# A change to a kernel

A Trainium2 kernel in raw Bass. Each change is traced through the code before it is run; then its result is given, and at the end why.

## The inputs

From the reference program:

~~~python
kernel_name = 'mk_conv_seq_d2_conv_nhwc256_r2_77eefb'
~~~

The reference program's inputs, by name, type and shape:

~~~text
x: float32 [2, 128, 128, 128]
L0_conv_n1_g: float32 [128]
L0_conv_n1_b: float32 [128]
L0_conv_n2_g: float32 [128]
L0_conv_n2_b: float32 [128]
L0_conv_w1: float32 [2, 8, 16, 16]
L0_conv_b1: float32 [2, 8, 16]
L0_conv_w2: float32 [2, 8, 16, 16]
L0_conv_b2: float32 [2, 8, 16]
L0_conv_mw1: float32 [128, 512]
L0_conv_mb1: float32 [512]
L0_conv_mw2: float32 [512, 128]
L0_conv_mb2: float32 [128]
L1_conv_n1_g: float32 [128]
L1_conv_n1_b: float32 [128]
L1_conv_n2_g: float32 [128]
L1_conv_n2_b: float32 [128]
L1_conv_w1: float32 [2, 8, 16, 16]
L1_conv_b1: float32 [2, 8, 16]
L1_conv_w2: float32 [2, 8, 16, 16]
L1_conv_b2: float32 [2, 8, 16]
L1_conv_mw1: float32 [128, 512]
L1_conv_mb1: float32 [512]
L1_conv_mw2: float32 [512, 128]
L1_conv_mb2: float32 [128]
~~~

## The kernel

This version passes the check below. Parts that the changes do not touch are left out, as marked.

~~~python
from contextlib import ExitStack
import numpy as np
import concourse.bass as bass
from concourse import mybir
F32 = mybir.dt.float32
F32R = mybir.dt.float32r
I32 = mybir.dt.int32
ALU = mybir.AluOpType
ACT = mybir.ActivationFunctionType
P = 128
IMAGES, LAYERS = 2, 2
H = W = C = 128
HALF = C // 2
BLOCK = 16
QUART = HALF // 2
BLOCKS = QUART // BLOCK
LATENT = 4 * C
CHUNKS = LATENT // P
KWS = W // 2
# ... lines 20 to 22 left out
GROUP = 4
CGROUPS = C // GROUP
BATCHES = KWS // GROUP
UNITS = 2 * BATCHES + 2
LN_EPS = 1e-5
LAM = 0.01
DC = float(np.sqrt(H * W))
THIRD = float(np.sqrt(3 / 8))
MAGIC = float(0x5F3759DF - 2 ** 22 - 2 ** 30)
STEPS = [(layer, image) for layer in range(LAYERS) for image in range(IMAGES)]
LAG = 2
PAIRS = TILES // 2
RS = PAIRS + 1
Z_POOL = TILES - 2
BATCH = (2, 4, 4, 5, 5, 5, 4, 3)
# ... lines 38 to 44 stand in the diff
R_DVE = 20
EARLY = 13
SOON = 24
V_DVE = SOON // 2 + 2
V_ACT = CGROUPS - V_DVE
R_POOL0 = TILES - R_DVE
ROW0_BATCH = 4
Z_DVE0 = TILES - sum(PRO_ACT) - sum(PRO_POOL)
SPEC_IN, VEC_IN = 16 * 13, 16 * 5
PAIRED = UNITS // 2
# ... lines 55 to 57 left out
HELD = TILES - 1
HELD_BANK = (6, 7, 0, 2)
def row_of():
    h = np.arange(P)
    h[:HALF], h[HALF] = np.arange(1, HALF + 1), 0
    return h
def dft_constants():
    n = np.arange(P, dtype=np.float64)
    h = row_of().astype(np.float64)
    turn = 2 * np.pi / P
    scale = 1 / np.sqrt(P)
    k = np.arange(EVEN, dtype=np.float64)
    cos = np.cos(turn * np.outer(n, k)) * scale
    sin = np.sin(turn * np.outer(n, k)) * scale
    fw = np.stack([cos[:, :KWS], -sin[:, :KWS]], 2)
    fw[:, 0, 1] = cos[:, KWS]
    fh = np.concatenate([np.cos(turn * np.outer(h, k)), np.sin(turn * np.outer(h, k[1:-1]))], 1) * scale
    k_of = np.concatenate([k, -k[1:-1]])
    ih = np.concatenate([np.cos(turn * np.outer(k_of, h[:HALF + 1])),
                         np.sin(turn * np.outer(k_of, -h[HALF + 1:]))], 1) * scale
    de = 2 * np.stack([cos, -sin], 2)[:, :KWS]
    do = 2 * np.stack([-sin, -cos], 2)[:, :KWS]
    for d in (de, do):
        d[:, 0, 0], d[:, 0, 1] = cos[:, 0], cos[:, KWS]
    reverse = (k_of[:, None] % P == -k_of[None] % P).astype(np.float64)
    block = (np.arange(P) % QUART) // BLOCK
# ... lines 84 to 90 stand in the diff
    def add(self, ins):
        ins.then_inc(self.sem, 1)
        self.n += 1
    def settle(self):
        at = self.base + self.n
        self.eng.wait_ge(self.sem, at if self.trip is None else self.trip * self.per + at)
    def enter(self, trip, per, first):
        self.base, self.n, self.trip, self.per = self.base + self.n - first * per, 0, trip, per
# ... lines 99 to 101 left out
def afno(nc, x, consts, params, out):
    ctx = ExitStack()
    with ctx:
        top = [(nc.sbuf_base + 63) // 64 * 64]
        def at(name, shape, offset, dtype=F32):
            return nc.alloc_sbuf_tensor_at(name, shape, dtype, offset=offset)
        def size(shape):
            return int(np.prod(shape[1:])) * 4
        def sb(name, shape, dtype=F32):
            offset = top[0]
            top[0] = (offset + size(shape) + 31) // 32 * 32
            return at(name, shape, offset, dtype)
        def sem(name):
            return ctx.enter_context(nc.semaphore(name))
        work_at = top[0]
        first = sb("first", [P, H, C])
# ... lines 118 to 120 left out
        for i in range(2):
            arena_at[i] = top[0]
            arena[i] = sb(f"arena{i}", [P, H, C])
        flat = [a[:, :, :].rearrange("p h c -> p (h c)") for a in arena]
        paired = [a.rearrange("p (t h e) -> p t h e", h=H, e=2) for a in flat]
        spectra = [a.rearrange("p (k a g b d) -> p k a g b d", a=2, g=2, b=2, d=QUART) for a in flat]
        columns_of = [a.rearrange("p (q c k) -> p q c k", q=2, c=HALF) for a in flat]
        def rows_of(s):
            return paired[s % 2]
        def spec_of(s):
            return spectra[(s + 1) % 2]
        def y_of(s):
            return columns_of[s % 2]
        def v_of(s):
            return paired[(s + 1) % 2]
        def resid_of(s):
# ... lines 137 to 144 stand in the diff
        vectors = sb("vectors", [P, 4, 2])
        b1v, dcbias = vectors[:, 2, :], vectors[:, 3, :]
        gain64, beta64 = ((vectors[:, i, 0:1], swapped[:, i, 1:2]) for i in range(2))
        b2rep = sb("b2rep", [P, 2, 2, HALF])
        b2cols = sb("b2cols", [P, 2, HALF, 2])
        betarow = sb("betarow", [P, C])
        gain1 = sb("gain1", [P, C])
        columns = sb("columns", [P, 2 + CHUNKS])
        gain2, beta2, mb1 = columns[:, 0:1], columns[:, 1:2], columns[:, 2:]
        mb1f = sb("mb1f", [P, LAYERS, CHUNKS])
        stats = sb("stats", [P, 2, 4 * ROWS, 3])
        rstd = sb("rstd", [P, 2, 4 * ROWS])
        var = sb("var", [P, 4 * ROWS])
        nt0 = sb("nt0", [P, 4 * ROWS])
        xout_at = top[0]
        xout = sb("xout", [P, 2, ROWS, C])
        assert top[0] <= nc.sbuf_usable_end, (top[0], nc.sbuf_usable_end)
# ... lines 162 to 168 stand in the diff
        yedge = at("yedge", [P, 2, 2, HALF, 2], o); o += size(yedge.shape)
        tedge = at("tedge", [P, 2, 2, C], o); o += size(tedge.shape)
        assert o <= work_at + EARLY * size([P, ROWS, C])
        o = work_at
        xnext = at("xnext", [P, 4, ROWS, C], o); o += size(xnext.shape)
        gz = at("gz", [P, 4, ROWS, C], o); o += size(gz.shape)
        hn = at("hn", [P, 2, ROWS, C], o); o += size(hn.shape)
        gel = at("gel", [P, 2, CHUNKS, TOK], o); o += size(gel.shape)
        hth = at("hth", [P, 2, TOK], o, F32R); o += size(hth.shape)
        htl = at("htl", [P, 2, TOK], o, F32R); o += size(htl.shape)
        mw1h = at("mw1h", [P, LAYERS, LATENT], o, F32R); o += size(mw1h.shape)
        mw1l = at("mw1l", [P, LAYERS, LATENT], o, F32R); o += size(mw1l.shape)
        mw2 = at("mw2", [P, LAYERS, CHUNKS, C], o); o += size(mw2.shape)
        hold = at("hold", [P, ROWS, C], o); o += size(hold.shape)
        mb2rep = at("mb2rep", [P, C], o); o += size(mb2rep.shape)
        xlast = at("xlast", [P, 2, ROWS, C], o); o += size(xlast.shape)
        shift = at("shift", [P, 2, 4 * ROWS], o); o += size(shift.shape)
        assert o <= work_end
        o = arena_at[1]
        pst = at("pst", [P, TILES * ROWS, 3], o); o += size(pst.shape)
        prs = at("prs", [P, TILES * ROWS], o); o += size(prs.shape)
        pnm = at("pnm", [P, TILES * ROWS], o); o += size(pnm.shape)
        pva = at("pva", [P, PB * ROWS], o); o += size(pva.shape)
        pn0 = at("pn0", [P, PB * ROWS], o); o += size(pn0.shape)
        ps = ctx.enter_context(nc.psum_tensor("ps", [P, 8, 512], F32))
        between = nc.dram_tensor("between", [IMAGES, H, W, C], F32).ap()
        aside = nc.dram_tensor("aside", [IMAGES, TILES, W, ROWS, C], F32).ap()
        cst_in, mask_in = sem("cst_in"), sem("mask_in")
        x_in = [sem(f"x_in{b}") for b in range(len(BATCH))]
        spec_in, gain_in, raw_in, mlp_in = sem("spec_in"), sem("gain_in"), sem("raw_in"), sem("mlp_in")
        vec_in = sem("vec_in")
        spec_built, dc_mm, spec_done = sem("spec_built"), sem("dc_mm"), sem("spec_done")
        st_pro, z_dve, z_act, z_pool, gz_done, r_done, r_dve = (
# ... lines 202 to 209 stand in the diff
        iw_mm, h2_done, rs_done = sem("iw_mm"), sem("h2_done"), sem("rs_done")
        iw_soon = sem("iw_soon")
        hn_done, t_mm, hi_out, lo_out = sem("hn_done"), sem("t_mm"), sem("hi_out"), sem("lo_out")
        f1_mm, gelu_out, f2_mm, x_out, mb2_done, z_new = (
            sem("f1_mm"), sem("gelu_out"), sem("f2_mm"), sem("x_out"), sem("mb2_done"), sem("z_new"))
        xn_in = [sem(f"xn_in{i}") for i in range(4)]
        x_st = [sem(f"x_st{i}") for i in range(2)]
        last_in, row0_in, row0_st = sem("last_in"), sem("row0_in"), sem("row0_st")
        early_st, late_st = sem("early_st"), sem("late_st")
        gz_st = [sem(f"gz_st{i}") for i in range(4)]
        resid_in = [sem(f"resid_in{i}") for i in range(3)]
        dve_own, pool_own = sem("dve_own"), sem("pool_own")
# ... lines 222 to 228 left out
        def transfers(sp, dram, tile, j, r, done, row0, store):
            last = isinstance(j, int) and 4 * j + r == TILES - 1
            h0 = tile_of(j, r) * ROWS + (1 if r % 2 == 0 or last else 0)
            whole = [(rows(dram, h0, ROWS - last), tile[:, 1:] if last else tile, done)]
            if last:
# ... lines 234 to 258 left out
        def place(c):
            return c % HALF, c // HALF
        def evict_a(copy, s, q, g, cg, r):
            dst = spec_of(s)[:, :, q, g ^ q, :, bass.ds(GROUP * cg, GROUP)]
            return copy(dst, ps[:, 2 + r].rearrange("p (i k r) -> p k r i", i=GROUP, r=2))
# ... lines 264 to 274 left out
        def evict_v(copy, s, cg, r):
            n = GROUP // 2
            return copy(v_of(s)[:, bass.ds(n * cg, n), :, :], ps[:, r].rearrange("p (t e h) -> p t h e", t=n, e=2))
        def load_weights(eng, p):
            for g in range(2):
                for r in range(2):
                    own_rows = slice(HALF * g + QUART * r, HALF * g + QUART * (r + 1))
                    turn = slice(None, None, -1 if r else 1)
                    for w, q0, q1, h in ((1, 0, 2, g), (0, 0, 1, g), (0, 1, 2, 1 - g)):
                        given_rows = slice(QUART * h, QUART * (h + 1))
                        eng.dma_start(wraw[own_rows, w, :, q0:q1], p["blocks"][given_rows, w, turn, q0:q1]).then_inc(
                            spec_in, 16)
            b2 = p["b2"].unsqueeze(0).to_broadcast([P, 2, 2, HALF])
            eng.dma_start(b2rep[:, :, :, :], b2).then_inc(spec_in, 16)
        @block.sync
        def _(sp):
            def load_vectors(layer):
                p = params[layer]
                halves = p["vectors"].rearrange("(r g i) v q -> g r i v q", r=2, g=2)
                for g in range(2):
                    own_rows = slice(HALF * g, HALF * (g + 1))
                    sp.dma_start(vectors[own_rows, 0:3, :], halves[g]).then_inc(vec_in, 16)
                    sp.dma_start(swapped[own_rows, :, :], halves[1 - g]).then_inc(vec_in, 16)
# ... lines 298 to 307 left out
            def load_first(b, a, n, h):
                sp.dma_start(first[:, a:a + n, :], rows(source[0], h, n)).then_inc(x_in[b], 16)
            at_row = [ROWS * sum(BATCH[:b]) for b in range(len(BATCH) + 1)]
            for b in range(len(BATCH)):
                lo, hi = at_row[b], at_row[b + 1]
                if lo <= HALF < hi:
                    load_first(b, lo, HALF - lo, lo + 1)
                    sp.dma_start(first[:, HALF, :], source[0][0]).then_inc(row0_in, 16)
                    load_first(b, HALF + 1, hi - HALF - 1, HALF + 1)
                else:
                    load_first(b, lo, hi - lo, lo + (lo < HALF))
            sp.dma_start(cst[:, :CONSTS - MASKS], consts[:, :CONSTS - MASKS]).then_inc(cst_in, 16)
# ... lines 320 to 324 left out
            for t in turns:
                if t < R_DVE:
                    sp.wait_ge(r_dve, t + 1)
                else:
                    sp.wait_ge(r_done, t - R_DVE + 1)
                sp.dma_start(aside[0, slot_of(t)], first[:, ROWS * t:ROWS * t + ROWS, :]).then_inc(
                    early_st if t < EARLY else late_st, 16)
            def put_aside(s, j, r):
                sp.wait_ge(r_done, R_POOL0 + TILES * s + 4 * j + r + 1)
                to = aside[(s + 1) % 2, bass.ds(4 * j + r, 1)].rearrange("t w h c -> w (t h) c")
                sp.dma_start(to, gz[:, r]).then_inc(gz_st[r], 16)
            for s, (layer, _) in enumerate(STEPS):
# ... lines 337 to 348 left out
                sp.wait_ge(y_done, (UNITS + 1) * (s + 1))
                if s % IMAGES == 0:
                    load_mlp(layer)
                if not last and STEPS[s + 1][0] != layer:
# ... lines 353 to 364 left out
                if not last:
# ... lines 366 to 374 left out
                if not last:
# ... lines 376 to 400 left out
        def _(pe):
            def dc_bias(n):
# ... lines 403 to 406 left out
                for q in range(2):
                    if q:
                        pe.wait_ge(dc_mm, 2 * n + 1)
                    for g in range(2):
                        rows_, cols = slice(HALF * g, HALF * g + QUART), slice(HALF * (g ^ q), HALF * (g ^ q) + HALF)
                        mm = pe.matmul(ps[cols, 7, q:q + 1], w1s[rows_, 0, q].rearrange("p r c -> p (r c)"),
                                       beta64[q][rows_], start=(q == 0), stop=True, skip_group_check=True)
                    mm.then_inc(dc_mm, 1)
# ... lines 415 to 421 left out
            def dft_w(s):
# ... lines 423 to 432 left out
                for cg in range(CGROUPS):
# ... lines 434 to 437 left out
                    for i in range(GROUP):
                        mm = pe.matmul(ps[:, 2 + cg % 4, P * i:P * i + P], rows_of(s)[:, (GROUP * cg + i) // 2, :, i % 2], FW,
                                       start=True, stop=True)
                    mm.then_inc(s1_mm, 1)
            def dft_h(s, n):
                g, q = spectrum_of(n), n % 2
                b = g // 2
                if g >= 2:
                    pe.wait_ge(g_out, 2 * BATCHES * s + g - 1)
                for i in range(GROUP):
                    mm = pe.matmul(ps[:, q, P * i:P * i + P],
                                   spec_of(s)[:, GROUP * b + i, q].rearrange("p g r c -> p (g r c)"), FH,
                                   start=True, stop=True)
                mm.then_inc(s2_mm, 1)
            def mix1(s, p):
                alone = p == 1
# ... lines 454 to 481 stand in the diff
                mm.then_inc(m1_mm, 2)
            def mix2(s, p):
                kws = 1 if p == 1 else GROUP
                if p >= 2:
                    pe.wait_ge(v_out, UNITS * s + 2 * p - 2)
                for q in range(2):
                    pe.wait_ge(o_out, UNITS * s + 2 * p + q + 1)
                    for i in range(kws):
                        for g in range(2):
                            own_rows = slice(HALF * g, HALF * (g + 1))
                            at_ = 2 * HALF * 2 * q + HALF * i
                            mm = pe.matmul(ps[:, 4 + 2 * (p % 2) + g, at_:at_ + HALF], osb[own_rows, q, i, :],
                                           w2s[own_rows, q].rearrange("p r c -> p (r c)"), start=True, stop=True)
                mm.then_inc(m2_mm, 2)
            def filter_(s):
# ... lines 497 to 499 left out
                dft_h(s, 0)
                for cg in (CGROUPS - 2, CGROUPS - 1):
                    evicted(s, cg)
                dft_h(s, 1)
                pe.wait_ge(spec_done, 1 + s // IMAGES)
                mix1(s, 0)
                for q in range(2):
                    dft_h(s, 4 + q)
                for p in range(PAIRED):
                    if p + 1 < PAIRED:
                        mix1(s, p + 1)
                    if p == EDGE_PAIR + 1:
                        pe.wait_ge(y_done, (UNITS + 1) * s + 2 * EDGE_PAIR + 2)
# ... lines 513 to 521 stand in the diff
                else:
                    pe.wait_ge(v_out, UNITS * s + UNITS - 2)
                    keep_warm(8, 6)
            def edges(s):
                pe.wait_ge(t_edge, s + 1)
                pe.wait_ge(v_out, UNITS * s + 2 * EDGE_PAIR)
                for i, m in enumerate((REVERSE, IDENT)):
                    mm = pe.matmul(ps[:, 6, 0:2 * C], m, tedge[:, i].rearrange("p k c -> p (k c)"),
                                   start=(i == 0), stop=(i == 1))
                mm.then_inc(x_mm, 1)
# ... lines 532 to 538 left out
            def first_pair(s, a, b):
# ... lines 540 to 545 left out
                t = slice(GROUP // 2 * a, GROUP // 2 * b)
                for bank, m, h0 in ((6, DE, 0), (7, DO, H - ROWS)):
                    dst = ps[:, bank - (2 if a else 0), 0:ROWS * GROUP * (b - a)]
                    mm = pe.matmul(dst, m, v_of(s)[:, t, h0:h0 + ROWS, :], start=True, stop=True)
                mm.then_inc(iw_soon if a == 0 else iw_mm, 1)
            def idft_h(s):
                pe.wait_ge(y_done, (UNITS + 1) * (s + 1) - 1)
                for cg in range(CGROUPS):
                    if cg == CGROUPS // 2:
                        pe.wait_ge(y_done, (UNITS + 1) * (s + 1))
                    if cg >= 4:
                        turned(s, cg - 4)
                    for i in range(GROUP):
                        ch, q = place(GROUP * cg + i)
                        mm = pe.matmul(ps[:, cg % 4, P * i:P * i + P],
                                       y_of(s)[:, q, ch, :], IH, start=True, stop=True)
                    mm.then_inc(ih_mm, 1)
                    if cg == SOON + 1:
                        first_pair(s, 0, SOON)
            def mlp_bias(s):
                pe.wait_ge(raw_in, RAW_IN * (s // IMAGES + 1))
                for m in range(CHUNKS):
                    mm = pe.matmul(ps[:, 3, m:m + 1], mw1raw[:, P * m:P * m + P], beta2[:, 0:1],
                                   start=(m == 0), stop=(m == CHUNKS - 1), skip_group_check=True)
                mm.then_inc(mlp_b_mm, 1)
            def idft_w(s, p):
                pe.wait_ge(h2_done, TILES * s + 2 * p)
                even = v_of(s)[:, :, bass.ds(p * ROWS, ROWS), :]
                odd = v_of(s)[:, :, bass.ds(p * -ROWS + (H - ROWS), ROWS), :]
                pe.matmul(ps[:, 6], DE, even, start=True, stop=True)
                if isinstance(p, int) and p == PAIRS - 1:
                    dst = ps[:, 7].rearrange("p (t h e) -> p t h e", h=ROWS, e=2)
                    pe.matmul(dst[:, :, 1:], DO, odd[:, :, 1:], start=True, stop=True, skip_group_check=True)
                    mm = pe.matmul(dst[:, :, 0], DE, odd[:, :, 0], start=False, stop=True, skip_group_check=True)
                else:
                    mm = pe.matmul(ps[:, 7], DO, odd, start=True, stop=True)
                mm.then_inc(iw_mm, 1)
            def turn(s, n, r):
# ... lines 584 to 586 left out
                for i in range(ROWS):
                    mm = pe.transpose(ps[:, 4 + r % 2, P * i:P * i + P], hn[:, r % 2, i, :], IDENT)
                mm.then_inc(t_mm, 1)
# ... lines 590 to 594 left out
            def fc1_held(s, m):
                if m == 0:
                    pe.wait_ge(lo_out, TILES * s)
                    pe.wait_ge(v_out, UNITS * s + UNITS - 2)
                products((s - 1) // IMAGES, HELD, m, ps[:, HELD_BANK[m]])
            def fc2_held(s):
                for m in range(CHUNKS):
                    pe.wait_ge(gelu_out, CHUNKS * (TILES * s - 1) + m + 1)
                    for i in range(ROWS):
                        mm = pe.matmul(ps[:, HELD % 2, P * i:P * i + P], gel[:, HELD % 2, m, P * i:P * i + P],
                                       mw2[:, (s - 1) // IMAGES, m, :], start=(m == 0 and i == 0), stop=(m == CHUNKS - 1),
                                       skip_group_check=True)
                mm.then_inc(f2_mm, 1)
# ... lines 608 to 613 left out
            def fc2(s, n, r, m):
# ... lines 615 to 617 left out
                for i in range(ROWS):
                    mm = pe.matmul(ps[:, r % 2, P * i:P * i + P], gel[:, r % 2, m, P * i:P * i + P], mw2[:, s // IMAGES, m, :],
                                   start=(m == 0 and i == 0), stop=(m == CHUNKS - 1), skip_group_check=True)
                if m == CHUNKS - 1:
                    mm.then_inc(f2_mm, 1)
# ... lines 623 to 674 left out
        @block.scalar
        def _(act):
            def a_out(s, q, g, j, r):
                act.wait_ge(s1_mm, CGROUPS * s + CGROUPS // 2 * q + CGROUPS // 4 * g + 4 * j + r + 1)
                evict_a(act.copy, s, q, g, 4 * j + r, r).then_inc(a_act, 1)
            def g_copy(s, n, q, first=False):
                act.wait_ge(s2_mm, 2 * BATCHES * s + spectrum_of(n) + 1)
# ... lines 682 to 700 stand in the diff
            def normal(s, j, r, part):
                n = 4 * j + r
                if part == 0:
                    act.wait_ge(rs_done, RS * s + 2 * j + r // 2 + 1)
                    if not (isinstance(j, int) and n < 2):
                        act.wait_ge(t_mm, TILES * s + n - 1)
                for i in (2 * part, 2 * part + 1):
                    row = resid_of(s)[:, bass.ds(ROWS * n + i, 1), :].rearrange("p h c -> p (h c)")
                    ins = act.activation(hn[:, r % 2, i, :], row, ACT.Identity,
                                         bias=shift[:, r // 2, r % 2 * ROWS + i:r % 2 * ROWS + i + 1],
                                         scale=rstd[:, r // 2, r % 2 * ROWS + i:r % 2 * ROWS + i + 1])
                if part:
                    ins.then_inc(hn_done, 1)
            def hi(s, n, r):
                act.wait_ge(t_mm, TILES * s + n + 1)
                act.copy(hth[:, r % 2, :], ps[:, 4 + r % 2]).then_inc(hi_out, 1)
            def gelu(s, n, r, m):
# ... lines 718 to 720 left out
                act.activation(gel[:, r % 2, m, :], ps[:, 2 + m % 2], ACT.Gelu, bias=mb1f[:, s // IMAGES, m:m + 1]).then_inc(
                    gelu_out, 1)
            def gelu_held(s, m):
# ... lines 724 to 726 left out
                act.activation(gel[:, HELD % 2, m, :], ps[:, HELD_BANK[m]], ACT.Gelu,
                               bias=mb1f[:, (s - 1) // IMAGES, m:m + 1]).then_inc(gelu_out, 1)
            act.dma_start(cst[:, CONSTS - MASKS:], consts[:, CONSTS - MASKS:]).then_inc(mask_in, 16)
            load_weights(act, params[0])
            for b in range(len(BATCH)):
                act.wait_ge(st_pro, b + 1)
                for t in range(sum(BATCH[:b + 1]) - PRO_ACT[b], sum(BATCH[:b + 1])):
                    for i in range(ROWS):
                        h = t * ROWS + i
                        ins = act.activation(zrow(0, h), pairs(first[:, h, :]), ACT.Identity,
                                             bias=pnm[:, h:h + 1], scale=prs[:, h:h + 1])
                    ins.then_inc(z_act, 1)
            for s in range(len(STEPS)):
# ... lines 740 to 745 left out
                            for r in ((0, 2) if s else range(4)):
                                a_out(s, q, g, j, r)
                if s:
                    for r in range(4):
                        act.wait_ge(gz_st[r], 16 * (TILES // 4) * s)
                else:
                    act.wait_ge(early_st, 16 * EARLY)
# ... lines 753 to 776 stand in the diff
                if s:
                    gelu_held(s, 0)
                    gelu_held(s, 1)
                act.wait_ge(y_done, (UNITS + 1) * (s + 1))
                with act.Fori(0, SOON // 4) as j:
                    for r in (0, 2):
                        v_out_(s, 4 * j + r, r)
# ... lines 784 to 817 left out
                for r in range(4):
                    tile(TILES // 4 - 1, r)
        @block.vector
        def _(dve):
            own = Chain(dve, dve_own)
            def scale_spectral(n):
                dve.wait_ge(dc_mm, 2 * (n + 1))
# ... lines 825 to 831 stand in the diff
                dve.nop().then_inc(spec_done, 1)
            def bn(buf, row, to):
                for i in range(ROWS - 2, -1, -2):
                    src = buf[:, bass.ds(row + i, 2), :].rearrange("p h c -> p c h")
                    ins = dve.bn_stats(to[:, i:i + 2, :].rearrange("p h k -> p (h k)"), src)
                return ins
            dve.nop().then_inc(x_out, X_CREDIT)
            def chain_step(b, k):
                n = ROWS * BATCH[b]
                own_rows = slice(ROWS * sum(BATCH[:b]), ROWS * sum(BATCH[:b]) + n)
                m2, v, y, t = pst[:, own_rows, 2], pva[:, 0:n], prs[:, own_rows], pn0[:, 0:n]
# ... lines 843 to 847 left out
                elif k == CHAIN - 1:
                    ins = dve.scalar_tensor_tensor(pnm[:, own_rows], pst[:, own_rows, 1], -1.0, y, ALU.mult, ALU.mult)
                    ins.then_inc(st_pro, 1)
# ... lines 851 to 862 left out
            for b in range(len(BATCH)):
# ... lines 864 to 867 left out
                for i in range(2 * BATCH[b]):
                    h = ROWS * t0 + 2 * i
                    src = first[:, h:h + 2, :].rearrange("p h c -> p c h")
                    ins = dve.bn_stats(pst[:, h:h + 2, :].rearrange("p h k -> p (h k)"), src)
                    if i == 2 * BATCH[b] - 1:
                        own.add(ins)
# ... lines 874 to 880 left out
            for b in range(len(BATCH)):
                t0 = sum(BATCH[:b])
                for t in range(t0 + PRO_POOL[b], t0 + BATCH[b] - PRO_ACT[b]):
                    for i in range(ROWS):
                        h = ROWS * t + i
                        ins = dve.tensor_scalar(zrow(0, h), pairs(first[:, h, :]), pst[:, h, 1:2], prs[:, h:h + 1],
                                                ALU.subtract, ALU.mult)
                    ins.then_inc(z_dve, 1)
# ... lines 889 to 892 left out
            def residual(t):
# ... lines 894 to 897 left out
                    dve.wait_ge(z_act, sum(PRO_ACT))
                    dve.wait_ge(z_pool, sum(PRO_POOL))
                    own.settle()
                else:
                    dve.wait_ge(r_dve, t)
                h = slice(ROWS * t, ROWS * t + ROWS)
                tmp = ps[:, 6].rearrange("p (h c) -> p h c", h=ROWS)
# ... lines 905 to 918 stand in the diff
                bias = b2cols[:, q].rearrange("p (g i) r -> p g i r", g=2).unsqueeze(3).to_broadcast([P, 2, QUART, kws, 2])
                at_ = GROUP * HALF * q
                src = ps[:, 4 + 2 * odd:6 + 2 * odd, at_:at_ + HALF * kws].rearrange(
                    "p g (j r i) -> p g i j r", j=kws, r=2)
                dve.tensor_tensor(v.rearrange("p (g i) j r -> p g i j r", g=2), src, bias, ALU.add).then_inc(v_out, 1)
                dve.wait_ge(v_out, UNITS * s + n + 1)
                own.add(dve.tensor_scalar(cl, v, -LAM, LAM, ALU.max, ALU.min))
                own.settle()
                if kws == 1 or isinstance(b, int) and b == 0:
                    edge = yedge[:, 0 if kws > 1 else 1, :, :, q].rearrange("p r c -> p c r")
                    ins = dve.tensor_tensor(edge, v[:, :, 0], cl[:, :, 0], ALU.subtract)
                    if kws == 1:
                        ins.then_inc(y_done, 1)
                        return
                    own.add(ins)
                    dst, v, cl = y_of(s)[:, q, :, 2:2 * GROUP], v[:, :, 1:], cl[:, :, 1:]
                else:
                    dst = y_of(s)[:, q, :, bass.ds(2 * GROUP * b, 2 * GROUP)]
                v, cl = (t.rearrange("p c j r -> p c (j r)") for t in (v, cl))
                dve.tensor_tensor(dst, v, cl, ALU.subtract).then_inc(y_done, 1)
            def edges(s):
                dve.wait_ge(y_done, (UNITS + 1) * s + 4)
# ... lines 941 to 944 left out
                for i, op in enumerate((ALU.add, ALU.subtract)):
                    ins = dve.tensor_tensor(tedge[:, i], yedge[:, :, 0].rearrange("p k c q -> p k (c q)"),
                                            yedge[:, :, 1].rearrange("p k c q -> p k (c q)"), op)
                ins.then_inc(t_edge, 1)
            def edges_out(s):
                dve.wait_ge(x_mm, s + 1)
                dst = y_of(s)[:, :, :, 0:2].rearrange("p q c r -> p r q c")
                src = ps[:, 6, 0:2 * C].rearrange("p (r c q) -> p r q c", r=2, q=2)
                for r in range(2):
                    ins = dve.tensor_scalar(dst[:, r], src[:, r], 0.5, None, ALU.mult)
                ins.then_inc(y_done, 1)
# ... lines 956 to 958 left out
            def split_weights(s):
# ... lines 960 to 963 left out
                dve.scalar_tensor_tensor(l, mw1raw[:, :], gain2[:, 0:1], h.bitcast(F32),
                                         ALU.mult, ALU.subtract).then_inc(mlp_w, 1)
# ... lines 966 to 968 left out
            def first_sums(s, a, b):
                t = slice(GROUP // 2 * a, GROUP // 2 * b)
                top, low = (by_row(resid_of(s)[:, ROWS * e:ROWS * e + ROWS, :])[:, :, t] for e in range(2))
                even, odd = (ps[:, bank - (2 if a else 0), 0:ROWS * GROUP * (b - a)].rearrange(
                    "p (t h e) -> p h t e", h=ROWS, e=2) for bank in (6, 7))
                return top, low, even, odd
            def h2_evens(s, a, b):
                top, low, even, _ = first_sums(s, a, b)
                own.add(dve.tensor_tensor(top, even, top, ALU.add))
                own.add(dve.tensor_tensor(low, even[:, ::-1], low, ALU.add))
            def h2_odds(s, a, b):
                top, low, _, odd = first_sums(s, a, b)
                own.add(dve.tensor_tensor(top, odd[:, ::-1], top, ALU.add))
                own.add(dve.tensor_tensor(low, low, odd, ALU.subtract))
            def h2(s, i, h):
                dve.wait_ge(iw_mm, PAIRS * s + 2 * i + h + 1)
                last = isinstance(i, int) and 2 * i + h == PAIRS - 1
                top, low = (by_row(resid_of(s)[:, bass.ds(ROWS * (4 * i + 2 * h + e), ROWS), :]) for e in range(2))
                even = ps[:, 6].rearrange("p (t h e) -> p h t e", h=ROWS, e=2)
                odd = ps[:, 7].rearrange("p (t h e) -> p h t e", h=ROWS, e=2)
                own.add(dve.tensor_tensor(top, even, top, ALU.add))
                if last:
                    dve.tensor_tensor(low[:, 0:1], odd[:, 0:1], low[:, 0:1], ALU.add)
                    own.add(dve.tensor_tensor(low[:, 1:], even[:, 2::-1], low[:, 1:], ALU.add))
                    own.settle()
                    dve.tensor_tensor(top[:, 0:3], odd[:, :0:-1], top[:, 0:3], ALU.add)
                    ins = dve.tensor_tensor(low[:, 1:], low[:, 1:], odd[:, 1:], ALU.subtract)
                else:
                    own.add(dve.tensor_tensor(low, even[:, ::-1], low, ALU.add))
                    own.settle()
                    dve.tensor_tensor(top, odd[:, ::-1], top, ALU.add)
                    ins = dve.tensor_tensor(low, low, odd, ALU.subtract)
                ins.then_inc(h2_done, 2)
            def lower(s, n, r):
                dve.wait_ge(hi_out, TILES * s + n + 1)
                dve.tensor_tensor(htl[:, r % 2, :], ps[:, 4 + r % 2], hth[:, r % 2, :].bitcast(F32),
                                  ALU.subtract).then_inc(lo_out, 1)
# ... lines 1006 to 1029 left out
            for s in range(len(STEPS)):
                last = s == len(STEPS) - 1
# ... lines 1032 to 1034 left out
                if s == 0:
                    for t in range(R_DVE):
                        residual(t)
                    dve.wait_ge(r_done, R_POOL0)
                else:
                    for q in range(2):
                        for g in range(2):
                            with dve.Fori(0, CGROUPS // 16) as j:
                                for r in (1, 3):
# ... lines 1044 to 1062 stand in the diff
                for b in range(1, EDGE_PAIR):
                    batch(b, (b + 1) % 2)
                with dve.Fori(EDGE_PAIR // 2, BATCHES // 2 - 1) as i:
                    own.enter(i, 4, EDGE_PAIR // 2)
                    for h in range(2):
# ... lines 1068 to 1074 stand in the diff
                        v_out_(s, 4 * j + r, r)
                if s % IMAGES == 0:
                    split_weights(s)
                dve.wait_ge(resid_in[0], RESID_IN[0] * (s + 1))
                v_out_(s, SOON + 1, 1)
                dve.wait_ge(iw_soon, s + 1)
                h2_evens(s, 0, SOON)
                v_out_(s, SOON + 3, 3)
# ... lines 1083 to 1085 left out
                def pair(i, h):
# ... lines 1087 to 1089 left out
                    nxt = not last and LAG <= known <= PAIRS
# ... lines 1091 to 1104 left out
                    if 3 <= known <= PAIRS or last and known > PAIRS:
                        x_new(s, i + (2 * h - 5) // 4, (2 * h - 5) % 4)
                    if main:
                        dve.wait_ge(h2_done, TILES * s + 2 * q + 2)
                        for e in range(2):
                            ins = bn(resid_of(s), (4 * i + 2 * h + e) * ROWS, stats[:, h, e * ROWS:(e + 1) * ROWS, :])
                    if nxt and known >= 4:
                        dve.wait_ge(z_new, Z_POOL * s + 2 * q - 6)
                    if nxt:
                        for e in range(2):
                            dve.wait_ge(xn_in[2 * h + e], 16 * ((TILES // 4 - h) * s + i))
                            rows_ = slice((2 + e) * ROWS, (3 + e) * ROWS)
                            ins = bn(xnext[:, 2 * h + e], 0, stats[:, h, rows_, :])
                    if nxt and known == PAIRS:
# ... lines 1119 to 1121 left out
                        for e in range(2):
                            ins = bn(xlast[:, e], 0, stats[:, h, e * ROWS:(e + 1) * ROWS, :])
                    if known == 1:
                        lower(s, 1, 1)
                    if main or nxt:
                        own.add(ins)
# ... lines 1128 to 1132 left out
                    if nxt and known == PAIRS:
                        x_new(s, i - 1, 0)
                        dve.wait_ge(rs_done, RS * (s + 1))
                        for e in range(2):
                            h0 = ROWS * tile_of(TILES // 4 - 1, 2 + e)
                            for k in range(ROWS):
                                row = e * ROWS + k
                                ins = dve.tensor_scalar(zrow(s + 1, h0 + k), pairs(xlast[:, e, k, :]),
                                                        rstd[:, h, row:row + 1], shift[:, h, row:row + 1],
                                                        ALU.mult, ALU.add)
                            ins.then_inc(z_dve, 1)
                    if 1 < known <= PAIRS:
                        lower(s, 2 * q - 1, (2 * h - 1) % 4)
                    if known > PAIRS and not last:
# ... lines 1147 to 1165 left out
                    pair(q // 2, q % 2)
                if last:
                    last_tile(s)
        @block.gpsimd
        def _(pool):
            own = Chain(pool, pool_own)
            def build_spectral(n):
                pool.wait_ge(spec_in, SPEC_IN * (n + 1))
# ... lines 1174 to 1179 stand in the diff
                        m = mask[:, sign, :].unsqueeze(1).unsqueeze(3).to_broadcast([P, 2, BLOCKS, BLOCK])
                        to = dst[:, :, col, :].rearrange("p q (b o) -> p q b o", b=BLOCKS)
                        own.add(pool.tensor_tensor(to, src, m, ALU.mult))
                own.add(pool.tensor_copy(b2cols[:, :, :, :], b2rep[:, :, :, :].rearrange("p q r c -> p q c r")))
                own.settle()
                pool.nop().then_inc(spec_built, 1)
            def scale(s, h0, tmp):
                pool.tensor_tensor(by_row(tmp), ztile(s, h0), gains(gain1[:, :]), ALU.mult).then_inc(gz_done, 1)
            def residual(to, xtile, tmp):
                pool.tensor_tensor(to, xtile, tmp, ALU.add).then_inc(r_done, 1)
            pool.wait_ge(mask_in, 16)
            build_spectral(0)
            for b in range(len(BATCH)):
                pool.wait_ge(st_pro, b + 1)
                for t in range(sum(BATCH[:b]), sum(BATCH[:b]) + PRO_POOL[b]):
                    for i in range(ROWS):
                        h = t * ROWS + i
                        ins = pool.tensor_scalar(zrow(0, h), pairs(first[:, h, :]), prs[:, h:h + 1], pnm[:, h:h + 1],
                                                 ALU.mult, ALU.add)
                    ins.then_inc(z_pool, 1)
# ... lines 1200 to 1203 left out
            for i in range(R_POOL0):
                if i >= 2:
                    pool.wait_ge(r_done, i - 1)
                h0 = ROWS * (R_DVE + i)
# ... lines 1208 to 1210 left out
                residual(first[:, h, :], first[:, h, :], xout[:, i % 2])
            for s in range(len(STEPS)):
                last = s == len(STEPS) - 1
                if not last and STEPS[s + 1][0] != STEPS[s][0]:
# ... lines 1215 to 1217 left out
                def z_rows(j, r):
                    h0 = ROWS * tile_of(j, r)
                    for k in range(ROWS):
                        row = (2 + r % 2) * ROWS + k
                        ins = pool.tensor_scalar(zrow(s + 1, h0 + k), pairs(xnext[:, r, k, :]), rstd[:, r // 2, row:row + 1],
                                                 shift[:, r // 2, row:row + 1], ALU.mult, ALU.add)
                    ins.then_inc(z_new, 1)
                def bias(s, j, r):
                    t = resid_of(s)[:, bass.ds(ROWS * (4 * j + r), ROWS), :]
                    b = mb2rep[:, :].unsqueeze(1).to_broadcast([P, ROWS, C])
                    if 4 * j + r == HELD and not last:
# ... lines 1229 to 1247 left out
                def biased(n):
                    pool.wait_ge(hn_done, TILES * s + n + 1)
                    bias(s, n // 4, n % 4)
                for n in range(TILES):
                    j, r = n // 4 - 1, n % 4
                    if j >= 0 and not last:
# ... lines 1254 to 1258 left out
                    if j >= 0 and not last:
# ... lines 1260 to 1263 left out
                if not last:
# ... lines 1265 to 1274 left out
def kernel(**inputs):
# ... lines 1276 to 1281 left out
    def given(name, a):
        a = _np.ascontiguousarray(a)
        arrays[f"in_{name}_dram"] = a
        return nc.dram_tensor(f"in_{name}_dram", a.shape, _mybir.dt.from_np(a.dtype), kind="ExternalInput").ap()
    def laid_out(layer):
        p = {n: _np.asarray(inputs[f"L{layer}_conv_{n}"]) for n in _PARAMS}
        def twice(a):
            return _np.concatenate([a, a], 0)
        def by_row(w):
            return w.reshape(2, 2, HALF, BLOCK).transpose(2, 0, 1, 3)
# ... lines 1292 to 1310 left out
~~~

## The check

Each version is built for the chip and then run in the instruction-level simulator with its race detector on. The run must end, and the outputs must be finite and agree with the reference within bounds. A version can fail by a data race, a semaphore race, a deadlock, NaN or inf, wrong values, a read of memory that it has not written, or a refusal by the build. The simulator fills memory that was never written with NaN and refuses most reads of bytes that still belong to an earlier tile.

## Change 1, to the kernel above

~~~diff
--- before.py
+++ after.py
@@ -38,7 +38,7 @@
 PRO_POOL = (0, 2, 2, 2, 2, 3, 1, 1)
 PRO_ACT = (2, 2, 2, 3, 3, 2, 2, 1)
 CHAIN = 10
-MASKS = 3 * BLOCKS
+MASKS = 4 * BLOCKS
 CONSTS = 7 * P + MASKS
 EVEN = KWS + 1
 PB = 8
@@ -84,7 +84,7 @@
     mask = (block[:, None] == np.arange(BLOCKS)[None]).astype(np.float64)
     parts = [fw.reshape(P, P), fh, ih, de.reshape(P, P).T, do.reshape(P, P).T, np.eye(P), reverse]
     sign = np.where(np.arange(P) % HALF < QUART, 1.0, -1.0)[:, None]
-    return np.concatenate([*parts, mask, sign * mask, -sign * mask], 1).astype(np.float32)
+    return np.concatenate([*parts, mask, sign * mask, -sign * mask, -mask], 1).astype(np.float32)
 class Chain:
     def __init__(self, eng, sem):
         self.eng, self.sem, self.base, self.trip, self.n = eng, sem, 0, None, 0
@@ -137,8 +137,8 @@
             return arena[s % 2]
         cst = sb("cst", [P, CONSTS])
         FW, FH, IH, DE, DO, IDENT, REVERSE = (cst[:, i * P:(i + 1) * P] for i in range(7))
-        mask = cst[:, 7 * P:].rearrange("p (s b) -> p s b", s=3)
-        w1s = sb("w1s", [P, 2, 2, 2, QUART])
+        mask = cst[:, 7 * P:].rearrange("p (s b) -> p s b", s=4)
+        w1s = sb("w1s", [P, 4, 2, 2, QUART])
         w2s = sb("w2s", [P, 2, 2, QUART])
         swapped = sb("swapped", [P, 3, 2])
         wraw = sb("wraw", [P, 2, 2, 2, BLOCK])
@@ -162,7 +162,6 @@
         mw1raw = at("mw1raw", [P, LATENT], xout_at + size([P, ROWS, C]))
         o = work_at
         gsb = at("gsb", [P, 2, GROUP, P], o); o += size(gsb.shape)
-        usb = at("usb", [P, 2, GROUP, P], o); o += size(usb.shape)
         osb = at("osb", [P, 2, GROUP, P], o); o += size(osb.shape)
         vsb = at("vsb", [P, 2, HALF, GROUP, 2], o); o += size(vsb.shape)
         csb = at("csb", [P, 2, HALF, GROUP, 2], o); o += size(csb.shape)
@@ -202,8 +201,7 @@
             sem(n) for n in ("st_pro", "z_dve", "z_act", "z_pool", "gz_done", "r_done", "r_dve"))
         s1_mm, a_act, a_dve = (sem(n) for n in ("s1_mm", "a_act", "a_dve"))
         s2_mm, m1_mm, m2_mm = sem("s2_mm"), sem("m1_mm"), sem("m2_mm")
-        g_out, e_out, u_out, o_out, v_out, y_done = (
-            sem(n) for n in ("g_out", "e_out", "u_out", "o_out", "v_out", "y_done"))
+        g_out, o_out, v_out, y_done = (sem(n) for n in ("g_out", "o_out", "v_out", "y_done"))
         t_edge, x_mm = sem("t_edge"), sem("x_mm")
         ih_mm, v_act, v_dve = sem("ih_mm"), sem("v_act"), sem("v_dve")
         mlp_w, mlp_b_mm, mlp_b = sem("mlp_w"), sem("mlp_b_mm"), sem("mlp_b")
@@ -454,28 +452,29 @@
                 if not alone:
                     pe.wait_ge(g_out, 2 * BATCHES * s + spectrum_of(2 * p + 1) + 1)
                 if p:
-                    pe.wait_ge(u_out, UNITS * s + 2 * p)
-                def quarters(j0, j1, depth, k0, k1, kind, start):
+                    pe.wait_ge(o_out, UNITS * s + 2 * p)
+                def quarters(j0, j1, depth, src, dst, kind, start=False):
                     for q in range(2):
                         for g in range(2):
                             own_rows = slice(HALF * g + depth[0], HALF * g + depth[1])
                             cols = slice(HALF * (g ^ q), HALF * (g ^ q) + HALF)
-                            dst = ps[cols, 2 + q].rearrange("p (j k) -> p j k", j=GROUP)[:, 0:j1 - j0] if alone else \
-                                ps[cols, 2 + q].rearrange("p (j k) -> p j k", j=GROUP)[:, j0:j1]
-                            mm = pe.matmul(dst[:, :, k0:k1], w1s[own_rows, kind, q].rearrange("p r c -> p (r c)"),
-                                           gsb[own_rows, q, j0:j1, k0:k1], start=start, stop=True, skip_group_check=True)
+                            to = ps[cols, 2 + q].rearrange("p (j k) -> p j k", j=GROUP)[:, j0:j1]
+                            mm = pe.matmul(to[:, :, dst[0]:dst[1]], w1s[own_rows, kind, q].rearrange("p r c -> p (r c)"),
+                                           gsb[own_rows, q, j0:j1, src[0]:src[1]], start=start, stop=True,
+                                           skip_group_check=True)
                     return mm
+                def sums(j0, j1, depth, even, plus, minus, start=False):
+                    quarters(j0, j1, depth, (0, EVEN), (0, EVEN), even, start)
+                    quarters(j0, j1, depth, (1, KWS), (EVEN, P), even)
+                    quarters(j0, j1, depth, (EVEN, P), (1, KWS), plus)
+                    return quarters(j0, j1, depth, (EVEN, P), (EVEN, P), minus)
                 if alone:
-                    quarters(0, 1, (QUART, HALF), 0, EVEN, 1, True)
-                    mm = quarters(0, 1, (QUART, HALF), EVEN, P, 0, False)
+                    mm = sums(0, 1, (QUART, HALF), 1, 3, 0, True)
                 elif p:
-                    quarters(0, GROUP, (0, HALF), 0, EVEN, 0, True)
-                    mm = quarters(0, GROUP, (0, HALF), EVEN, P, 1, False)
-                else:
-                    quarters(1, GROUP, (0, HALF), 0, EVEN, 0, True)
-                    quarters(1, GROUP, (0, HALF), EVEN, P, 1, False)
-                    quarters(0, 1, (0, QUART), 0, EVEN, 0, False)
-                    quarters(0, 1, (0, QUART), EVEN, P, 1, False)
+                    mm = sums(0, GROUP, (0, HALF), 0, 1, 2, True)
+                else:
+                    sums(1, GROUP, (0, HALF), 0, 1, 2, True)
+                    sums(0, 1, (0, QUART), 0, 1, 2)
                     for q in range(2):
                         mm = pe.matmul(ps[:, 2 + q, 0:1], IDENT, dcbias[:, q:q + 1], start=False, stop=True,
                                        skip_group_check=True)
@@ -513,9 +512,9 @@
                     mix2(s, p)
                     if p == EDGE_PAIR:
                         edges(s)
-                    if p and p + 2 < PAIRED:
+                    if p + 3 < PAIRED:
                         for q in range(2):
-                            dft_h(s, 2 * p + 4 + q)
+                            dft_h(s, 2 * p + 6 + q)
                 if s:
                     fc1_held(s, 0)
                     fc1_held(s, 1)
@@ -682,19 +681,12 @@
                 if not first:
                     act.wait_ge(m1_mm, UNITS * s + n - 1)
                 act.copy(gsb[:, q].rearrange("p j k -> p (j k)"), ps[:, q]).then_inc(g_out, 1)
-            def e_copy(s, n, q, kws=GROUP):
+            def o_relu(s, n, q, kws=GROUP):
                 act.wait_ge(m1_mm, UNITS * s + n + 1)
                 if not (isinstance(n, int) and n < 2):
-                    act.wait_ge(o_out, UNITS * s + n - 1)
-                src = ps[:, 2 + q].rearrange("p (j k) -> p j k", j=GROUP)
-                act.copy(usb[:, q, 0:kws, 0:EVEN], src[:, 0:kws, 0:EVEN]).then_inc(e_out, 1)
-            def o_relu(s, n, q, kws=GROUP, first=False):
-                act.wait_ge(u_out, UNITS * s + n + 1)
-                if not first:
                     act.wait_ge(m2_mm, UNITS * s + n - 1)
                 dst = osb[:, q, 0:kws, :].rearrange("p j k -> p (j k)")
-                src = usb[:, q, 0:kws, :].rearrange("p j k -> p (j k)")
-                act.activation(dst, src, ACT.Relu, bias=b1v[:, q:q + 1]).then_inc(o_out, 1)
+                act.activation(dst, ps[:, 2 + q, 0:P * kws], ACT.Relu, bias=b1v[:, q:q + 1]).then_inc(o_out, 1)
             def v_out_(s, cg, r):
                 act.wait_ge(ih_mm, CGROUPS * s + cg + 1)
                 evict_v(act.copy, s, cg, r).then_inc(v_act, 1)
@@ -753,24 +745,18 @@
                 for q in range(2):
                     g_copy(s, q, q, first=True)
                 for q in range(2):
-                    e_copy(s, q, q)
-                for q in range(2):
-                    o_relu(s, q, q, first=True)
-                for q in range(2):
-                    e_copy(s, 2 + q, q, kws=1)
-                o_relu(s, 2, 0, kws=1)
+                    o_relu(s, q, q)
                 for q in range(2):
                     g_copy(s, 4 + q, q)
-                o_relu(s, 3, 1, kws=1)
+                for q in range(2):
+                    o_relu(s, 2 + q, q, kws=1)
                 def batch(b, last=False):
                     n = 2 * b + 2
-                    for q in range(2):
-                        e_copy(s, n + q, q)
-                    o_relu(s, n, 0)
                     if not last:
                         for q in range(2):
                             g_copy(s, n + 2 + q, q)
-                    o_relu(s, n + 1, 1)
+                    for q in range(2):
+                        o_relu(s, n + q, q)
                 with act.Fori(1, BATCHES - 1) as b:
                     batch(b)
                 batch(BATCHES - 1, last=True)
@@ -825,7 +811,7 @@
                 own.add(dve.tensor_scalar(dcbias[:, :], ps[:, 7, 0:2], DC, None, ALU.mult))
                 own.add(dve.tensor_scalar(betarow[0:1, :], betarow[0:1, :], DC, None, ALU.mult))
                 for q in range(2):
-                    for kind in range(2):
+                    for kind in range(4):
                         t = w1s[:, kind, q].rearrange("p r c -> p (r c)")
                         own.add(dve.tensor_scalar(t, t, gain64[q], None, ALU.mult))
                 own.settle()
@@ -905,14 +891,6 @@
                 own.add(dve.tensor_tensor(by_row(tmp), ztile(0, ROWS * t), gains(ps[:, 7, C:2 * C]), ALU.mult))
                 own.settle()
                 dve.tensor_tensor(first[:, h, :], first[:, h, :], tmp, ALU.add).then_inc(r_dve, 1)
-            def combine(s, n, q, kws=GROUP):
-                dve.wait_ge(e_out, UNITS * s + n + 1)
-                odd = ps[:, 2 + q].rearrange("p (j k) -> p j k", j=GROUP)[:, 0:kws, EVEN:]
-                u = usb[:, q, 0:kws, :]
-                ops = (ALU.add, ALU.subtract) if kws > 1 else (ALU.subtract, ALU.add)
-                dve.tensor_tensor(u[:, :, EVEN:], u[:, :, 1:KWS], odd, ops[1])
-                ins = dve.tensor_tensor(u[:, :, 1:KWS], u[:, :, 1:KWS], odd, ops[0])
-                ins.then_inc(u_out, 1)
             def shrink(s, n, b, q, odd, kws=GROUP):
                 dve.wait_ge(m2_mm, UNITS * s + n + 1)
                 v, cl = vsb[:, q, :, 0:kws], csb[:, q, :, 0:kws]
@@ -1044,19 +1022,13 @@
                                     a_out(s, q, g, j, r)
                         if q == 0 and s % IMAGES == 0:
                             scale_spectral(s // IMAGES)
-                combine(s, 0, 0)
-                combine(s, 1, 1)
                 for q in range(2):
-                    combine(s, 2 + q, q, kws=1)
                     shrink(s, q, 0, q, 0)
                 for q in range(2):
-                    combine(s, 4 + q, q)
                     shrink(s, 2 + q, BATCHES, q, 1, kws=1)
                 edges(s)
-                def batch(b, odd, last=False):
+                def batch(b, odd):
                     for q in range(2):
-                        if not last:
-                            combine(s, 2 * b + 4 + q, q)
                         shrink(s, 2 * b + 2 + q, b, q, odd)
                         if isinstance(b, int) and b + 1 == EDGE_PAIR and q == 0:
                             edges_out(s)
@@ -1068,7 +1040,7 @@
                         batch(2 * i + h, 1 - h)
                 own.leave(BATCHES // 2 - 1)
                 batch(BATCHES - 2, 1)
-                batch(BATCHES - 1, 0, last=True)
+                batch(BATCHES - 1, 0)
                 dve.wait_ge(y_done, (UNITS + 1) * (s + 1))
                 with dve.Fori(0, SOON // 4) as j:
                     for r in (1, 3):
@@ -1174,6 +1146,7 @@
                 if n:
                     pool.wait_ge(y_done, (UNITS + 1) * IMAGES * n)
                 for dst, raw, cols in ((w1s[:, 0], wraw[:, 0], ((0, 1), (1, 0))), (w1s[:, 1], wraw[:, 0], ((1, 0), (0, 2))),
+                                       (w1s[:, 2], wraw[:, 0], ((1, 3), (0, 1))), (w1s[:, 3], wraw[:, 0], ((0, 2), (1, 3))),
                                        (w2s[:, :], wraw[:, 1], ((0, 1), (1, 0)))):
                     for col, (j, sign) in enumerate(cols):
                         src = raw[:, j].unsqueeze(2).to_broadcast([P, 2, BLOCKS, BLOCK])
~~~

### Trace

1. The diff, hunk by hunk.
 - MASKS becomes 4*BLOCKS, and a `-mask` plane is added.
 - `mask` is viewed with s=4; `w1s` gets four kinds.
 - `usb` is removed, so osb, vsb, csb, yedge and tedge move down in the work area.
 - Semaphores e_out and u_out go.
 - `mix1` builds sums and differences in PSUM banks 2 and 3, and waits on o_out.
 - `filter_` issues `dft_h(2p+6+q)` one pair earlier.
 - ACT: `e_copy` goes; `o_relu` reads PSUM.
 - DVE: gain over 4 kinds; `combine` and its calls go.
 - Pool: builds kinds 2 and 3.

2. Signs. The old code gave low = even + odd and high = even - odd, with even from kind 0 and odd from kind 1; for kws=1, even came from kind 1, odd from kind 0, with low = even - odd. The planes are 0=+m, 1=+sm, 2=-sm, 3=-m. Kind 1 is ((1,0),(0,2)), and its negation ((1,3),(0,1)) is kind 2. Kind 0 is ((0,1),(1,0)), and its negation ((0,2),(1,3)) is kind 3. `sums(..., 0, 1, 2)` and `sums(..., 1, 3, 0)` match. Gain scaling runs `for kind in range(4)` before spec_done, so all four kinds are written and scaled first.

3. Are the accumulate bits right? With start=True the first `quarters` call clears each bank over the quadrants written. For one q, g=0 and g=1 go to different 64-partition halves, so neither clears the other. Columns 0..64 are written; then source 1..63 goes to 65..127 where bits are clear and overwrites (63 columns each side). The two odd calls then add. For p=0, j=1..3 start, j=0 finds clear bits and overwrites, then dcbias adds to column 0. The Trainium skill's PSUM page gives exactly this overwrite-or-add rule. Values hold.

4. Space. With ROWS=4, three 65536-byte buffers make 196608. The rest: cst 3616, w1s 2048, w2s 512, swapped 32, wraw 512, vectors 32, b2rep 1024, b2cols 1024, betarow 512, gain1 512, columns 32, mb1f 32, stats 384, rstd 128, var 64, nt0 64, xout 4096, in total 14624. That is 211232, under 212992 by 1760, before the base offset, which is not printed. Growth is 1024. No refusal is shown.

5. Work-area aliasing after the shift: gsb 0, osb 4096, vsb 8192, csb 12288, yedge 16384, tedge 18432, end 20480. These lie over xnext (0..8191), gz (8192..16383) and hn (16384..20479).
 - Does vsb or csb hit gz while `put_aside` still reads it? ACT waits `gz_st[r]` before g_copy. DVE writes vsb after m2_mm, which follows o_out, which follows that wait.
 - yedge over hn: m2_mm follows PE's earlier transposes in PE order.
 - osb over xnext: ACT writes it after s1_mm of the step, which needs the z rows made from xnext. At s=0, 20480 bytes is less than EARLY's 26624.

6. Counts. UNITS=34, PAIRED=17. PE: mix1(0) makes m1_mm 2. ACT o_relu 0,1 wait 1,2 and make o_out 2. mix1(1) waits o_out 2 and makes m1_mm 4. g_copy(4), g_copy(5) wait m1_mm 3,4, so gsb is kept for mix1(1). mix2(0) makes m2_mm 2; o_relu 2,3 wait m2_mm 1,2. dft_h(6), dft_h(7) (spectra 4,5) wait g_out 3,4. Batch b=1: g_copy 6,7 wait s2_mm 5,6 and m1_mm 5,6 from mix1(2), which waited o_out 4. Last: p=13 issues dft_h 32,33; g_copy 32,33 wait m1_mm 31,32; mix1(16) waits g_out 32 and o_out 32. No cycle.

7. Banks 2 and 3: ACT reads them in o_relu, and mix1(p) waits o_out 34s+2p, so reader and writer alternate. After the loop, mix2(16) has waited o_out 34, so held products and idft_h follow.

8. What did the removed `combine` order? It made DVE a link between mix1 and osb: o_relu waited u_out, which DVE gave only after everything earlier in its program. At s=0 that earlier work is `for t in range(R_DVE): residual(t)` and `dve.wait_ge(r_done, R_POOL0)`. Does any access rely on that?
 - residual uses `tmp = ps[:, 6]` as scratch and reads `ps[:, 7, C:2 * C]`, for t=0..19.
 - mix2(1) writes `ps[:, 4 + 2 * (p % 2) + g]`, that is banks 6 and 7, all 128 partitions, columns 0..63 and 256..319.
 - mix2's own bank wait is `if p >= 2: pe.wait_ge(v_out, ...)`; p=1 has none.

9. The new chain to mix2(1) at s=0. ACT's gate is `act.wait_ge(early_st, 16 * EARLY)`, which covers only 13 of the residual tiles; the transfers wait `r_dve, t + 1`. Then g_copy 0,1, mix1(0), o_relu 0,1, mix1(1), mix2(0), o_relu 2,3, mix2(1): only PE and ACT, with waits on s2_mm, g_out, m1_mm, o_out and m2_mm. The one printed DVE signal there is `pe.wait_ge(spec_done, 1 + s // IMAGES)`.

10. Could spec_done follow the residuals? In the DVE loop the printed `scale_spectral(s // IMAGES)` is inside the `for q` loop of the `else`, so it does not serve s=0. After the residuals the s=0 branch has only the r_done wait, then the shrinks. So the first scale_spectral comes before the residual loop, in left-out lines, and spec_done reaches 1 before tile 0. It does not order tiles 13..19.

11. So tiles 13..19 on DVE, writing and reading bank 6 and reading bank 7, are unordered with mix2(1) on PE. In the old code o_relu(2) needed u_out, hence combine(2), hence the end of the residuals. Dft_w's banks 2..5 and dft_h's 0 and 1 never touch 6 and 7, so no eviction wait covers this. The PE lines at the head of filter_ and in dft_w are left out; a wait on r_dve there is not visible. The PSUM page makes a TensorE write against a VectorE access of one bank and quadrant a collision. Overwritten tmp would also spoil the residual.

12. Later steps: banks 6 and 7 were last read by h2, whose h2_done leads through rs_done and hn_done to work that ACT and PE finish before the filter. Banks 4 and 5 at mix2(0) are covered by the dft_w evictions. Only s=0 is exposed.

13. Weighing: arithmetic, counts, bits and aliasing hold. The fault met first is the lost DVE ordering ahead of mix2(1) in step 0, a bank 6 and 7 conflict with residual tiles 13 to 19. The forecast is a data race, with the left-out PE lines as the main doubt.

Verdict before the run: it fails with a data race (chance of passing: 30 in 100).

### Result

The version failed with a data race.

~~~text
PsumBankConflict: PSUM bank conflict (core 0): PE WRITE(ps) and the earlier DVE READ(ps) both use PSUM bank 6, partitions 0-31, and nothing orders them: the earlier instruction is DVE instruction #203 and engine PE is only synchronized with DVE instructions through #189.
Prior Instruction I-11729 : DVE TensorTensor wait:S[dve_own]>=111 out=[dt.float32@first_49_set+9728:[[16384, 128], [1, 512]]] in=[dt.float32@first_49_set+9728:[[16384, 128], [1, 512]], dt.float32@ps_set+3072:[[4096, 128], [1, 512]]] op=AluOpType.add  update:S[r_dve]++1
Current Instruction I-1549 :  PE Matmult wait:S[o_out]>=3 out=[dt.float32@ps_set+3072:[[4096, 128], [1, 64]]] in=[dt.float32@w2s_54_set:[[128, 64], [1, 64]], dt.float32@osb_71_set:[[1024, 64], [1, 128]]] start_tensor_calc=True stop_tensor_calc=True tile_size=(64, 128) tile_position=(0, 0) 
~~~

## Trying a fix

Step 11 of the trace found this: PE's `o_out>=3` write is mix2(1), q=0, in bank 6; DVE #203 is a residual addition reading `tmp` there, with PE ordered only through #189. PE needs the final `r_dve` count before the step-0 mix2(1), the first filter product in banks 6 and 7.

~~~diff
--- before.py
+++ after.py
@@ -484,4 +484,6 @@
                 if p >= 2:
                     pe.wait_ge(v_out, UNITS * s + 2 * p - 2)
+                elif s == 0 and p == 1:
+                    pe.wait_ge(r_dve, R_DVE)
                 for q in range(2):
                     pe.wait_ge(o_out, UNITS * s + 2 * p + q + 1)
~~~

`r_dve` reaches 20 only after residual(19), so all DVE scratch and gain reads of banks 6 and 7 precede mix2(1). The printed residuals need nothing PE issues later, and no later increment disturbs this wait. Later odd pairs wait on `v_out`. No space or count changes. The remaining risk is a second hidden fault: another order that `combine` supplied. Chance of passing: 84 in 100.

The patched version passed the check.

The pass confirms that the missing order between DVE's residuals and `mix2(0, 1)` was the fault, and the check found no second one; the patched version was not run on a chip. The patch cures it: the count of 20 comes after tile 19's last access. It keeps the change whole and gives up only the overlap of that `mix2`, and of what PE issues after it, with the residual tail. A wait on `r_dve` before ACT's `o_relu(s, 2 + q, q, kws=1)` at step 0 would also order them.

## Why change 1 failed

A bank that one engine uses as scratch needs an order, by a wait or a chain of waits, before another engine writes it. `mix2` has its own wait for its banks only under `if p >= 2`. Before the change, u_out from `combine`, which followed the residual loop in DVE order, protected pair 1. A chip could be harmed too if the accesses overlap in time: the Trainium skill's PSUM page gives a TensorE write against a VectorE access of one bank and quadrant as PSUM_COLLISION, with wrong data.

The trace in hindsight. Step 9 decided it, after step 8 had asked what the removed `combine` ordered. One clause of step 12 is false: at s=2 the last read of bank 7 before the filter is not h2's, since `scale_spectral(1)` reads `ps[:, 7, 0:2]` in DVE's loop after it; PE's spec_done wait covers that read, so the step's conclusion stands. Step 9's chain leaves out `mix1(2)`, which PE issues before `mix2(1)`; it waits o_out 4 and adds no DVE link. Steps 10 and 11 rested on left-out lines, and the result settles that no unseen wait on r_dve covers the pair. Step 12's account of banks 6 and 7 in later steps is only partly printed; the patched version, whose new wait is limited to `s == 0`, passes, which supports it. Step 4's open point, the base offset that was not printed, was already settled by change 1's run, which got past the build.

To carry over. When a change removes an engine's link from a semaphore chain, list what that engine did earlier in its program, and check that each buffer or PSUM bank it read or wrote there is still ordered, by a wait or a chain of waits, before another engine's conflicting access.
